# A change to a kernel

A Trainium2 kernel in raw Bass. Each change is traced through the code before it is run; then its result is given, and at the end why.

## The inputs

From the reference program:

~~~python
kernel_name = 'mk_adaln_attn_ffn_d1_seqx_r4_bd2cd5'
~~~

The reference program's inputs, by name, type and shape:

~~~text
x: float32 [16, 256, 256]
itok_B_0_8: int32 [16]
itok_B_0_15: int32 [16]
L0_cond_W1: float32 [10, 256, 64]
L0_cond_b1: float32 [10, 64]
L0_cond_W2: float32 [10, 64, 256]
L0_cond_b2: float32 [10, 256]
L0_cond_gamma: float32 [10, 256]
L0_cond_beta: float32 [10, 256]
L0_attn_segment_pos: int32 [2, 512]
L0_attn_Wq: float32 [256, 256]
L0_attn_Wk: float32 [16, 256]
L0_attn_Wv: float32 [16, 256]
L0_attn_Wf: float32 [256, 256]
L0_attn_bf: float32 [256]
L0_cond2_fc1_w: float32 [1024, 256]
L0_cond2_fc1_b: float32 [1024]
L0_cond2_fc2_w: float32 [192, 1024]
L0_cond2_fc2_b: float32 [192]
L0_cond2_experts_w: float32 [16, 64, 1024]
L0_cond2_experts_b: float32 [16, 64]
L0_ffn_w1_w: float32 [1024, 256]
L0_ffn_w1_s: float32 [1024]
L0_ffn_w2_w: float32 [1024, 256]
L0_ffn_w2_s: float32 [1024]
L0_ffn_h1_w: float32 [1024, 1024]
L0_ffn_h1_s: float32 [1024]
L0_ffn_h2_w: float32 [1024, 1024]
L0_ffn_h2_s: float32 [1024]
L0_ffn_w3_w: float32 [256, 1024]
L0_ffn_w3_s: float32 [256]
~~~

## The kernel

This version passes the check below. Parts that the changes do not touch are left out, as marked.

~~~python
from contextlib import ExitStack
import numpy as np
import concourse.bass as bass
from concourse import mybir
F32 = mybir.dt.float32
F32R = mybir.dt.float32r
BF16 = mybir.dt.bfloat16
I32 = mybir.dt.int32
U16 = mybir.dt.uint16
ALU = mybir.AluOpType
ACT = mybir.ActivationFunctionType
AX = mybir.AxisListType
P = 128
B, T, D = 16, 256, 256
KD = D // P
NT = T // P
TOK = B * T
# ... lines 18 to 23 left out
KH = HID // P
# ... lines 25 to 28 left out
HEAD = 1
HEAD_STARTED = "xa_split expert_split y_ready yc_split out_ready unit_mm act_ready y_stored x1_stored x1_out out_stored c12_ready low_step".split()
TW = 512
TILES = TOK // TW
# ... lines 33 to 40 left out
CHUNKS = 2 * KB
A11, A12, A22, S1, S2, S3, S4, A21 = range(8)
STORED = 7
FACTORS = (A11, A12, S2, S3, A22, S1, S4)
# ... lines 45 to 51 left out
CHECKED = CHUNKS + W_PIECES
# ... lines 53 to 70 left out
def build(nc, x_t, x_tok, lang, expert, cond_w1, cond_w2, cond_vec, w_qv, w_k, w_f, b_f, ident_d, mask_d, key_row_d,
          fc1_w, fc1_b, fc2_w, fc2_b, exp_w, exp_b, ffn_d, hid_d, ffn_s, out_t):
    ctx = ExitStack()
    with ctx:
# ... lines 75 to 105 left out
        for name in """
# ... lines 107 to 109 left out
                keys_hi keys_low q_hi q_low q_again keys_moved values_moved
# ... lines 111 to 115 left out
                unit_mm raw_ready hi_ready act_ready y_ready y_stored
                comb_made comb_checked comb_stored low_step bits_max bits_summed flag_ready
# ... lines 118 to 122 left out
        comb_loaded = [sem(f"comb_loaded_{i}") for i in range(2)]
# ... lines 124 to 147 left out
        values_new = sb("values_new", [P, NT, 32], F32, one)
# ... lines 149 to 179 left out
        fc2b_lo = sb("fc2b_lo", [P, KH, BT, P], F32R, two)
# ... lines 181 to 201 left out
        def is_first(n):
            return isinstance(n, int) and n == 0
# ... lines 204 to 215 left out
        def _(sp):
            def load_front(n):
                l = sp.value_load(lang[0:1, bass.ds(n, 1)], min_val=0, max_val=L - 1)
                if not is_first(n):
                    sp.wait_ge(s["adapted_mm"], n)
                sp.dma_start(xt[:, :, :], x_t[:, :, bass.ds(n * T, T)]).then_inc(s["front_loaded"], 16)
                if is_first(n):
# ... lines 223 to 225 left out
                if not is_first(n):
# ... lines 227 to 231 left out
            def load_resid(b):
                if not is_first(b):
# ... lines 234 to 252 left out
            def load_expert(t, ids):
                if t:
                    sp.wait_ge(s["expert_split"], HEAD + BT * t)
                for j, e in enumerate(ids):
                    sp.dma_start(exp_raw[:, j], exp_w[bass.ds(e, 1)].rearrange("a p k h -> p (a k) h")).then_inc(s["expert_loaded"], 16)
            def load_expert_bias(t, ids):
# ... lines 259 to 261 left out
                for j, e in enumerate(ids):
# ... lines 263 to 272 left out
            def load_w(pair, j):
                if j >= W_RING:
                    sp.wait_ge(s["h_mm"], KB * (2 * PRODUCTS * pair + (j - W_RING) // 2 + 1))
                elif pair:
# ... lines 277 to 301 left out
            for c in range(2):
                sp.dma_start(comb[c][:, A11:A11 + 3, :], hid_d[c, :, 0:3, :]).then_inc(comb_loaded[c % 2], 16)
                sp.dma_start(comb[c][:, A21, :], hid_d[c, :, 3, :]).then_inc(comb_loaded[c % 2], 16)
# ... lines 305 to 343 left out
            for t in range(1, TILES - 1):
# ... lines 345 to 349 left out
            sp.wait_ge(s["xa_split"], HEAD + TILES)
            sp.wait_ge(s["y_stored"], HEAD + 16)
            sp.dma_start(yc[:, :, :], y_scratch[:, :, 0:TW]).then_inc(s["yc_loaded"], 16)
            sp.wait_ge(s["comb_stored"], 16 * CHUNKS)
            sp.wait_ge(s["comb_checked"], CHUNKS)
# ... lines 355 to 358 left out
            store_y(TILES - 1)
            sp.wait_ge(s["y_stored"], HEAD + 16 * TILES)
# ... lines 361 to 374 left out
            sp.wait_ge(s["out_stored"], HEAD + 16 * TILES)
        @block.gpsimd
        def _(pool):
# ... lines 378 to 387 left out
            def rstd_of(n):
                pool.wait_ge(s["veps_ready"], n + 1)
                if isinstance(n, int) and n == 0:
                    pool.wait_ge(s["const_made"], 5)
                nc.gpsimd.tensor_tensor(rstd[:, :], veps[:, :], half[:, :], ALU.pow).then_inc(s["rstd_ready"], 1)
            def high_again(n, t):
                pool.wait_ge(s["q_hi"], NT * n + t + 1)
                settle(pool, "pool_settled")
                nc.gpsimd.tensor_copy(q_parts[:, t, :, 2 * HD:3 * HD], q_parts[:, t, :, 0:HD]).then_inc(s["q_again"], 1)
            def move_keys(n, odd, late):
                pool.wait_ge(s["keys_low"], n + 1)
                pool.wait_ge(s["keys_out"], n + 1)
                if late:
                    pool.wait_ge(s["score_mm"], UNITS * (n - 1))
                settle(pool, "pool_settled")
                for par in range(2):
                    nc.gpsimd.tensor_scalar(keys[odd][:, par, :], keys_new[:, :].bitcast(F32), key_row[:, 1 + par:2 + par], None,
                                            ALU.mult).then_inc(s["keys_moved"], 1)
            def move_values(n, odd, late):
                pool.wait_ge(s["qv_out"], NT * (n + 1))
                if late:
                    pool.wait_ge(s["late_mm"], n - 1)
                settle(pool, "pool_settled")
                nc.gpsimd.tensor_copy(values[odd][:, :, :], values_new[:, :, :]).then_inc(s["values_moved"], 1)
            def causal(b, f):
                pool.wait_ge(s["exp_done"], UNITS * b + 2 * f + 2)
                settle(pool, "pool_settled")
                first = score_fill(f)[0]
                v = p1[:, first // 4] if f in LATE else p0[:, first // 2]
                v = v.rearrange("p a c t -> p (a c) t")[:, :, 0:P]
# ... lines 418 to 423 stand in the diff
                    causal(b, 0)
# ... lines 425 to 452 stand in the diff
            high_again(0, 1)
            all_iterations(pool, iteration)
# ... lines 455 to 461 stand in the diff
                settle(pool, "pool_settled")
                for j in range(BT):
                    nc.gpsimd.tensor_copy(fc2b_hi[:, :, j, SHARED - P:P], exp_raw[:, j]).then_inc(s["expert_hi"], 1)
# ... lines 465 to 474 stand in the diff
        def _(act):
            def hidden(n):
                act.wait_ge(s["hidden_mm"], n + 1)
                nc.scalar.activation(h_t[0:A, :], side[0][0:A, 0:T], ACT.Relu, bias=vec[0:A, 4:5]).then_inc(s["hidden_out"], 1)
            def affine(n):
                act.wait_ge(s["norm_t_mm"], n + 1)
                for k in range(KD):
                    last = nc.scalar.activation(norm_t[:, k, :], side[0][:, k * T:(k + 1) * T], ACT.Identity,
                                                bias=vec[:, 2 + k:3 + k], scale=vec[:, k:k + 1])
                last.then_inc(s["norm_t_out"], 1)
            def queries_out(n, odd, t, j):
                act.wait_ge(s["q_t_mm"], 4 * n + 2 * t + j + 1)
                nc.scalar.activation(q_t[odd][:, 4 * j:4 * (j + 1), t * P:(t + 1) * P], ring[j][:, :].rearrange("p (c t) -> p c t", c=4),
                                     ACT.Copy).then_inc(s["q_t_out"], 1)
            def exponential(b, u):
                act.wait_ge(s["score_mm"], UNITS * b + u + 1)
                f, par = u // 2, u % 2
                first = score_fill(f)[0]
                dst = p1[:, first // 4, par] if f in LATE else p0[:, first // 2, par]
                nc.scalar.activation(dst.rearrange("p c t -> p (c t)"), score_bank[par][:, :], ACT.Exp).then_inc(s["exp_done"], 1)
            def products_out(b, late):
                act.wait_ge(s["late_mm" if late else "early_mm"], b + 1)
                g = 2 if late else 0
                nc.scalar.activation(pv[:, g:g + 2, :], ring[0 if late else 1][:, :].rearrange("p (g t) -> p g t", g=2),
                                     ACT.Copy).then_inc(s["late_out" if late else "early_out"], 1)
            def attention_out(b):
                act.wait_ge(s["att_t_mm"], b + 1)
                nc.scalar.activation(att_t[:, :, :], side[1][:, :].rearrange("p (k t) -> p k t", k=KD), ACT.Copy).then_inc(s["att_t_out"], 1)
            def maxima_out(n):
                act.wait_ge(s["max_t_mm"], n + 1)
                if not is_first(n):
                    act.wait_ge(s["maxima_moved"], 64 * n)
                nc.scalar.activation(m_t[:, :], max_bank[1][0:4 * NP, 0:T], ACT.Copy).then_inc(s["max_t_out"], 1)
            def iteration(b, odd, front, maxima, softmax, tail):
                if maxima:
                    queries_out(b + 1, 1 - odd, 0, 0)
                    queries_out(b + 1, 1 - odd, 0, 1)
                if front:
# ... lines 513 to 516 left out
                if softmax:
                    for u in range(0, 4):
                        exponential(b, u)
                if maxima:
                    queries_out(b + 1, 1 - odd, 1, 0)
                    queries_out(b + 1, 1 - odd, 1, 1)
                if softmax:
                    for u in range(4, 8):
                        exponential(b, u)
                if front:
# ... lines 527 to 529 left out
                if softmax:
                    for u in range(8, 12):
                        exponential(b, u)
                if maxima:
                    maxima_out(b + 1)
                if maxima and not front:
# ... lines 536 to 538 left out
            def load_chunk(c):
                act.wait_ge(s["comb_stored"], 16 * (c - 1))
                act.wait_ge(s["comb_checked"], c - 1)
                act.dma_start(comb[c % 2][:, A11:A11 + 3, :], hid_d[c, :, 0:3, :]).then_inc(comb_loaded[c % 2], 16)
                act.dma_start(comb[c % 2][:, A21, :], hid_d[c, :, 3, :]).then_inc(comb_loaded[c % 2], 16)
            def finish_chunk(c):
                act.wait_ge(s["comb_made"], 4 * (c + 1))
                layer, k = divmod(c, KB)
                if c:
                    act.wait_ge(s["comb_stored"], 16 * c)
                act.dma_start(hid_scratch[layer, :, :, k, :].rearrange("s p c -> p s c"), comb[c % 2][:, 0:STORED, :]).then_inc(s["comb_stored"], 16)
                if c:
                    act.wait_ge(s["comb_checked"], c)
                if c > 1:
                    act.wait_ge(s["low_step"], HEAD + c - 1)
                nc.scalar.activation(junk[:, :], low_halves(comb[c % 2][:, 0:STORED, :].rearrange("p s c -> p (s c)")), ACT.Copy,
                                     accum_out=low_sums[:, c:c + 1]).then_inc(s["comb_checked"], 1)
            def check_piece(t):
                act.wait_ge(s["comb_checked"], t + 2)
                nc.scalar.activation(junk[:, 0:PIECE], low_halves(ffn_w[:, t * PIECE:(t + 1) * PIECE]), ACT.Copy,
                                     accum_out=low_sums[:, t + CHUNKS:t + CHUNKS + 1]).then_inc(s["low_step"], 1)
            act.wait_ge(s["front_loaded"], 80)
            hidden(0)
            affine(0)
            all_iterations(act, iteration)
            act.wait_ge(s["ffn_loaded"], 16)
            def cond2_tile(t):
                for m in range(KH):
                    if t == 0 and m == 0:
# ... lines 568 to 574 stand in the diff
                    act.wait_ge(s["unit_mm"], HEAD + (KH + KD) * t + m + 1)
                    if m >= 2:
                        act.wait_ge(s["act_ready"], HEAD + KH * t + m - 1)
                    elif t:
                        act.wait_ge(s["act_ready"], HEAD + KH * t)
                    bank = banks[m % 6 if t else FIRST_BANKS[m]]
                    nc.scalar.activation(g_raw[:, m % 2, :], bank[:, :], ACT.Gelu, bias=fc1_bias[:, m:m + 1]).then_inc(s["raw_ready"], 1)
            for t in range(TILES):
                cond2_tile(t)
                if t < TILES - 1:
                    finish_chunk(t + 1)
                if t < W_PIECES:
                    check_piece(t)
            act.wait_ge(s["raw_ready"], KH * TILES)
            act.sem_inc(s["phase2_over"], 1)
            act.wait_ge(s["phase2_over"], 4)
            def high(pair, o, k):
                run = 2 * pair
                if o >= OP_RING:
                    if o == OPERANDS - 1:
                        act.wait_ge(s["w3_part"], 2 * pair + 1)
                    else:
                        act.wait_ge(s["h_mm"], KB * (2 * PRODUCTS * pair + o - OP_RING + 1))
                elif pair:
                    if o == 1:
                        act.wait_ge(s["w3_part"], 2 * pair)
                    else:
                        act.wait_ge(s["out_mm"], 2 * KD * (pair - 1) + (KD if o == 0 else 2 * KD))
                if o == 0:
                    act.wait_ge(s["prod_ready"], 2 * KH * pair + 0 * KB + k + 1)
                elif o == 1:
                    act.wait_ge(s["prod_ready"], 2 * KH * pair + 1 * KB + k + 1)
                elif o == P3:
                    act.wait_ge(s["prod_ready"], 2 * KH * pair + 3 * KB + k + 1)
                elif o % PRODUCTS == P6 and o < 2 * PRODUCTS:
                    act.wait_ge(s["t2_ready"], KB * (run + o // PRODUCTS) + k + 1)
                elif o % PRODUCTS == P7 and o < 2 * PRODUCTS:
                    act.wait_ge(s["t3_ready"], KB * (run + o // PRODUCTS) + k + 1)
                elif o % PRODUCTS == P4 and o < 2 * PRODUCTS:
                    act.wait_ge(s["t4_ready"], KB * (run + o // PRODUCTS) + k + 1)
                elif o % PRODUCTS == P5 and o < 2 * PRODUCTS:
                    act.wait_ge(s["t1_ready"], KB * (run + o // PRODUCTS) + k + 1)
                elif o in (PRODUCTS, 2 * PRODUCTS):
                    act.wait_ge(s["x11_ready"], KB * (run + o // PRODUCTS - 1) + k + 1)
                elif o in (PRODUCTS + 1, 2 * PRODUCTS + 1):
                    act.wait_ge(s["x21_ready"], KB * (run + o // PRODUCTS - 1) + k + 1)
                elif o in (PRODUCTS + P3, 2 * PRODUCTS + 2):
# ... lines 622 to 635 left out
            def hidden_layer(pair, layer):
# ... lines 637 to 642 left out
                def gelu(block, row, m, src, made):
                    nc.scalar.activation(x_blk[:, at[block], m], src, ACT.Gelu, scale=sc[:, KB * row + m:KB * row + m + 1]).then_inc(s[made], 1)
# ... lines 645 to 693 left out
        def _(dve):
            def add_adapted(n):
                dve.wait_ge(s["adapted_mm"], n + 1)
                nc.vector.tensor_tensor(u[:, :, :], side[1][:, :].rearrange("p (t d) -> p t d", t=NT), xtok[:, :, :], ALU.add).then_inc(s["u_out"], 1)
# ... lines 698 to 705 left out
                nc.vector.tensor_scalar(veps[:, :], moments[:, :, 1], EPS, None, ALU.add).then_inc(s["veps_ready"], 1)
            def normalise(n):
                dve.wait_ge(s["rstd_ready"], n + 1)
                for t in range(NT):
                    nc.vector.tensor_scalar(norm[:, t, :], u[:, t, :], moments[:, t, 0:1], rstd[:, t:t + 1],
                                            ALU.subtract, ALU.mult).then_inc(s["norm_ready"], 1)
            def keys_of(n):
                dve.wait_ge(s["keys_mm"], n + 1)
                if not is_first(n):
                    dve.wait_ge(s["keys_moved"], 2 * n)
                src = side[0]
                nc.vector.tensor_scalar(keys_new[:, :], src[:, 0:T], key_row[:, 0:1], None, ALU.add).then_inc(s["keys_hi"], 1)
                dve.wait_ge(s["keys_hi"], n + 1)
                nc.vector.tensor_tensor(keys_new[32:64, :], src[32:64, 0:T], keys_new[32:64, :].bitcast(F32), ALU.subtract).then_inc(s["keys_low"], 1)
                nc.vector.tensor_tensor(keys_new[96:128, :], src[96:128, 0:T], keys_new[96:128, :].bitcast(F32), ALU.subtract).then_inc(s["keys_out"], 1)
            def queries_of(n, t):
                dve.wait_ge(s["qv_mm"], NT * n + t + 1)
                if not is_first(n):
                    dve.wait_ge(s["values_moved"], n)
# ... lines 725 to 728 left out
                nc.vector.scalar_tensor_tensor(out=q_parts[:, t, :, HD:2 * HD].bitcast(F32R), in0=q, scalar=QSCALE, in1=q_parts[:, t, :, 0:HD],
                                               op0=ALU.mult, op1=ALU.subtract).then_inc(s["q_low"], 1)
# ... lines 731 to 737 left out
            def split_fc1(k):
                dve.wait_ge(s["raw_loaded"], 64)
                nc.vector.tensor_copy(fc1_hi[:, k, :], fc1_raw[:, k, :]).then_inc(s["fc1_hi_made"], 1)
                dve.wait_ge(s["fc1_hi_made"], k + 1)
                nc.vector.tensor_tensor(fc1_lo[:, k, :], fc1_raw[:, k, :], fc1_hi[:, k, :].bitcast(F32), ALU.subtract).then_inc(s["fc1_split"], 1)
            def split_maxima(b):
                dve.wait_ge(s["max_out"], UNITS * (b + 1))
                nm = neg_max[:, :, :, :].rearrange("p t c a -> p t a c")
                nc.vector.tensor_copy(m2[:, :, :, 0, :].bitcast(F32R), nm).then_inc(s["m2_hi"], 1)
                dve.wait_ge(s["m2_hi"], b + 1)
                nc.vector.tensor_tensor(m2[:, :, :, 1, :].bitcast(F32R), nm, m2[:, :, :, 0, :], ALU.subtract).then_inc(s["m2_ready"], 1)
            def attention(b, t):
                dve.wait_ge(s["pv_t_mm"], NT * b + t + 1)
                o = side[t][:, :].rearrange("p (h c) -> p h c", h=NH)
                nc.vector.reciprocal(recip[:, t, :], o[:, :, HD]).then_inc(s["recip_done"], 1)
                dve.wait_ge(s["recip_done"], NT * b + t + 1)
                nc.vector.tensor_tensor(att[:, t, :].rearrange("p (h c) -> p h c", h=NH), o[:, :, 0:HD],
                                        recip[:, t, :].rearrange("p (h c) -> p h c", c=1).broadcast_to([P, NH, HD]), ALU.mult).then_inc(s["att_out"], 1)
            def add_residual(b):
                dve.wait_ge(s["resid_loaded"], 16 * (b + 1))
                dve.wait_ge(s["x1_stored"], HEAD + 16 * b)
                dve.wait_ge(s["proj_mm"], b + 1)
                for m in range(KD):
                    nc.vector.scalar_tensor_tensor(out=x1[:, m, :], in0=side[0][:, m * T:(m + 1) * T], scalar=bf[:, m:m + 1], in1=resid[:, m, :],
                                                   op0=ALU.add, op1=ALU.add).then_inc(s["x1_out"], 1)
            def iteration(b, odd, front, maxima, softmax, tail):
                if not tail:
                    split_fc1(b + 1)
                if maxima:
                    maximum(b + 1, 0)
# ... lines 768 to 773 stand in the diff
                if tail:
                    attention(b - 1, 0)
                if maxima:
                    maximum(b + 1, 4)
                if tail:
                    attention(b - 1, 1)
                if maxima:
                    maximum(b + 1, 5)
                if front:
                    normalise(b + 2)
                if maxima:
                    for u in range(6, 10):
                        maximum(b + 1, u)
                if front:
                    keys_of(b + 2)
                if maxima:
                    maximum(b + 1, 10)
                    maximum(b + 1, 11)
                    split_maxima(b + 1)
                if front:
                    queries_of(b + 2, 0)
                if tail:
# ... lines 796 to 806 stand in the diff
                dve.wait_ge(s["score_mm"], UNITS * (B - 1))
                dve.wait_ge(s["qv_mm"], NT * B)
                for j in range(BT):
                    nc.vector.tensor_copy(fc2b_hi[:, :, j, 0:SHARED - P], fc2_raw[:, :, P:SHARED]).then_inc(s["fc2_hi_made"], 1)
                dve.wait_ge(s["fc2_hi_made"], BT)
                for j in range(BT):
                    nc.vector.tensor_tensor(fc2b_lo[:, :, j, 0:SHARED - P], fc2_raw[:, :, P:SHARED], fc2b_hi[:, :, j, 0:SHARED - P].bitcast(F32),
                                            ALU.subtract).then_inc(s["fc2_split"], 1)
            def split_fc2a():
                nc.vector.tensor_copy(fc2a_hi[:, :, :], fc2_raw[:, :, 0:P]).then_inc(s["fc2_hi_made"], 1)
                dve.wait_ge(s["fc2_hi_made"], 1 + BT)
                nc.vector.tensor_tensor(fc2a_lo[:, :, :], fc2_raw[:, :, 0:P], fc2a_hi[:, :, :].bitcast(F32), ALU.subtract).then_inc(s["fc2_split"], 1)
            def split_x(t):
                dve.wait_ge(s["xa_loaded"], 16 * (t + 1))
                if not is_first(t):
                    dve.wait_ge(s["unit_mm"], HEAD + (KH + KD) * (t - 1) + KH)
                nc.vector.tensor_copy(xa_hi[:, :, :], xa[:, :, :]).then_inc(s["xa_hi"], 1)
                dve.wait_ge(s["xa_hi"], t + 1)
                nc.vector.tensor_tensor(xa_lo[:, :, :], xa[:, :, :], xa_hi[:, :, :].bitcast(F32), ALU.subtract).then_inc(s["xa_split"], 1)
            nc.vector.memset(w1c[:, :, :], 0.0).then_inc(s["row_made"], 1)
            nc.vector.memset(h_t[A:A + 1, :], 1.0).then_inc(s["row_made"], 1)
            dve.wait_ge(s["front_loaded"], 80)
            add_adapted(0)
            normalise(0)
            dve.wait_ge(s["const_made"], 5)
            dve.wait_ge(s["const_loaded"], 112)
            keys_of(0)
            queries_of(0, 0)
            queries_of(0, 1)
            all_iterations(dve, iteration)
            def y_low(t):
                dve.wait_ge(s["yc_hi"], t + 1)
                nc.vector.tensor_tensor(yc_lo[:, t % 2], yc[:, :, :], yc_hi[:, t % 2].bitcast(F32), ALU.subtract).then_inc(s["yc_split"], 1)
            def split_first_y():
                dve.wait_ge(s["yc_loaded"], 16)
                dve.wait_ge(s["unit_mm"], HEAD + (KH + KD) * (TILES - 1) + KH)
                nc.vector.tensor_copy(yc_hi[:, 0], yc[:, :, :]).then_inc(s["yc_hi"], 1)
                y_low(0)
            def fold_low():
                dve.wait_ge(s["comb_checked"], CHUNKS)
                dve.wait_ge(s["low_step"], HEAD + W_PIECES)
                nc.vector.tensor_reduce(low_top[:, :], low_sums[:, :], AX.X, ALU.max).then_inc(s["low_step"], 1)
                dve.wait_ge(s["low_step"], HEAD + W_PIECES + 1)
                nc.vector.tensor_scalar(low_bits[:, :], low_top[:, :], 1.0, None, ALU.min).then_inc(s["bits_max"], 1)
            def cond2_tile(t, more):
                if not more:
                    fold_low()
                for m in range(KH):
                    dve.wait_ge(s["raw_ready"], KH * t + m + 1)
# ... lines 856 to 865 stand in the diff
                else:
                    dve.wait_ge(s["bits_summed"], 1)
                    nc.vector.tensor_copy(low_count[:, :], banks[2][0:1, 0:1]).then_inc(s["flag_ready"], 1)
                    split_first_y()
                dve.wait_ge(s["bias_loaded"], 16 * (1 + BT) + 16 * BT * (t + 1))
                if not is_first(t):
                    dve.wait_ge(s["y_stored"], HEAD + 16 * t)
                dve.wait_ge(s["unit_mm"], HEAD + (KH + KD) * t + KH + 1)
                nc.vector.tensor_scalar(y[:, 0, :], banks[6][:, :], fc2_bias[:, 0:1], None, ALU.add).then_inc(s["y_ready"], 1)
                dve.wait_ge(s["unit_mm"], HEAD + (KH + KD) * t + KH + 2)
                for j in range(BT):
                    nc.vector.tensor_scalar(y[:, 1, j * T:(j + 1) * T], banks[7][:, j * T:(j + 1) * T], fc2_bias[:, 1 + j:2 + j], None, ALU.add).then_inc(s["y_ready"], 1)
            cond2_tile(0, True)
            with dve.Fori(1, TILES - 1) as t:
                cond2_tile(t, True)
            cond2_tile(TILES - 1, False)
            dve.wait_ge(s["y_ready"], HEAD + 3 * TILES)
            dve.wait_ge(s["flag_ready"], 1)
            dve.sem_inc(s["phase2_over"], 1)
            dve.wait_ge(s["phase2_over"], 4)
            def low(pair, o, k):
                dve.wait_ge(s["op_hi"], KB * (OPERANDS * pair + o) + k + 1)
                nc.vector.tensor_tensor(op_lo[:, o % OP_RING, k], x_blk[:, operand_home(o), k], op_hi[:, o % OP_RING, k].bitcast(F32),
                                        ALU.subtract).then_inc(s["op_ready"], 1)
            def gated(pair, half, m):
                n = 2 * KH * pair + KH * half + m
                dve.wait_ge(s["sil_ready"], n + 1)
                dve.wait_ge(s["in_mm"], 2 * n + 2)
# ... lines 894 to 896 left out
            def hidden_layer(pair, layer):
# ... lines 898 to 900 left out
                for k in range(KB):
# ... lines 902 to 905 left out
                    nc.vector.tensor_tensor(x_blk[:, at["t1"], k], x_blk[:, at["b12"], k], x_blk[:, at["b11"], k], ALU.subtract).then_inc(s["t1_ready"], 1)
                for k in range(KB):
# ... lines 908 to 912 left out
                    nc.vector.tensor_tensor(x_blk[:, at["t2"], k], x_blk[:, at["b22"], k], x_blk[:, at["t1"], k], ALU.subtract).then_inc(s["t2_ready"], 1)
                for k in range(KB):
                    low(pair, o + P6, k)
                    nc.vector.tensor_tensor(x_blk[:, at["t3"], k], x_blk[:, at["b22"], k], x_blk[:, at["b12"], k], ALU.subtract).then_inc(s["t3_ready"], 1)
                for k in range(KB):
                    nc.vector.tensor_tensor(x_blk[:, at["t4"], k], x_blk[:, at["b21"], k], x_blk[:, at["t2"], k], ALU.subtract).then_inc(s["t4_ready"], 1)
                    low(pair, o + P7, k)
                for m in range(KB):
# ... lines 921 to 923 left out
                    nc.vector.tensor_tensor(u2[:, m, :], banks[4 + m][:, :], u2[:, m, :], ALU.add).then_inc(s["u2_ready"], 1)
                for m in range(KB):
# ... lines 926 to 928 left out
                    nc.vector.tensor_tensor(u3[:, m, :], banks[m][:, :], u2[:, m, :], ALU.add).then_inc(s["u3_ready"], 1)
                if layer == 0 and pair < PAIRS - 1:
                    y_low(2 * pair + 2)
                for m in range(KB):
# ... lines 933 to 936 left out
                    nc.vector.tensor_tensor(x_blk[:, at["c21"], m], banks[4 + m][:, :], u3[:, m, :], ALU.add).then_inc(s["c21_ready"], 1)
                for m in range(KB):
                    low(pair, o + PRODUCTS, m)
                    product_done(P5, m)
                    nc.vector.tensor_tensor(x_blk[:, at["c22"], m], banks[m][:, :], u3[:, m, :], ALU.add).then_inc(s["c22_ready"], 1)
                for m in range(KB):
                    low(pair, o + PRODUCTS + 1, m)
                    product_done(P3, m)
                    nc.vector.tensor_tensor(x_blk[:, at["c12"], m], banks[m][:, :], u2[:, m, :], ALU.add).then_inc(s["c12_ready"], 1)
            for pair in range(PAIRS):
# ... lines 947 to 950 left out
                if pair == 0:
                    dve.wait_ge(s["y_stored"], HEAD + 16 * TILES)
# ... lines 953 to 963 left out
                for half in range(2):
                    if pair or half:
                        dve.wait_ge(s["out_stored"], HEAD + 16 * (2 * pair + half))
                    for m in range(KD):
                        dve.wait_ge(s["out_mm"], KD * (2 * pair + half) + m + 1)
                        nc.vector.scalar_tensor_tensor(out=outs[:, m, :], in0=banks[4 + 2 * half + m][:, :], scalar=SC_W3[:, m:m + 1], in1=resid2[:, half, m, :],
                                                       op0=ALU.mult, op1=ALU.add).then_inc(s["out_ready"], 1)
        @block.tensor
        def _(pe):
            mm = nc.tensor.matmul
            def adapter_in(n, tail):
                pe.wait_ge(s["front_loaded"], 80 * (n + 1))
                if not is_first(n):
# ... lines 977 to 982 left out
            def adapter_out(n):
                pe.wait_ge(s["hidden_out"], n + 1)
                if not is_first(n):
# ... lines 986 to 1002 left out
            def project_queries(n, t, tail):
# ... lines 1004 to 1006 left out
                elif not is_first(n):
# ... lines 1008 to 1012 left out
            def queries_transposed(n, t, j, tail):
# ... lines 1014 to 1018 left out
                elif tail and (t, j) == (1, 0):
                    pe.wait_ge(s["late_out"], n - 1)
                elif t == 1:
# ... lines 1022 to 1026 left out
            def max_scores(n, odd, u):
# ... lines 1028 to 1034 left out
                elif u == 1 and not is_first(n):
                    pe.wait_ge(s["max_t_out"], n)
                elif u >= 2:
# ... lines 1038 to 1049 left out
            def scores(b, odd, u):
                if u == 0:
                    pe.wait_ge(s["maxima_moved"], 64 * (b + 1))
                if u >= 2 or not is_first(b):
# ... lines 1054 to 1058 left out
            def products(b, odd, late, maxima):
                pe.wait_ge(s["masked"], FILLS * b + (6 if late else 3))
                if maxima:
# ... lines 1062 to 1064 left out
                if not late:
                    pe.wait_ge(s["values_moved"], b + 1)
# ... lines 1067 to 1079 left out
            def products_transposed(b, t, front):
                if t == 0:
                    pe.wait_ge(s["early_out"], b + 1)
                    pe.wait_ge(s["late_out"], b + 1)
                    if front:
# ... lines 1085 to 1087 left out
                elif front:
# ... lines 1089 to 1101 left out
            def project_out(b, front):
                pe.wait_ge(s["att_t_out"], b + 1)
                if front:
# ... lines 1105 to 1109 left out
            def hidden_tile(bank, m):
                cols = slice(m * P, (m + 1) * P)
                passes = [(w, v, k) for w, v in ((fc1_hi, xa_hi), (fc1_hi, xa_lo), (fc1_lo, xa_hi)) for k in range(KD)]
                for i, (w, v, k) in enumerate(passes):
                    last = mm(bank, w[:, k, cols], v[:, k, :], start=i == 0, stop=i == len(passes) - 1)
                last.then_inc(s["unit_mm"], 1)
            def first_tile(m):
                if m == 0:
                    pe.wait_ge(s["fc1_split"], KD)
                    pe.wait_ge(s["xa_split"], HEAD + 1)
                    pe.wait_ge(s["max_out"], UNITS * B)
                elif m == 1:
                    pe.wait_ge(s["max_t_out"], B)
                elif m in (2, 3):
                    pe.wait_ge(s["exp_done"], UNITS * B + m - 3)
                elif m in (4, 5):
                    pe.wait_ge(s["raw_ready"], m - 3)
                else:
                    pe.wait_ge(s["late_out" if m == 6 else "early_out"], B)
                hidden_tile(banks[FIRST_BANKS[m]][:, :], m)
            def iteration(b, odd, front, maxima, softmax, tail):
                other = 1 - odd
                if maxima:
                    queries_transposed(b + 1, 0, 0, tail)
                    queries_transposed(b + 1, 0, 1, tail)
                if front:
                    adapter_in(b + 2, tail)
                if maxima:
                    max_scores(b + 1, other, 0)
                    max_scores(b + 1, other, 1)
                if front:
                    adapter_out(b + 2)
# ... lines 1142 to 1147 stand in the diff
                    max_scores(b + 1, other, 2)
                if softmax:
                    scores(b, odd, 1)
                if maxima:
                    max_scores(b + 1, other, 3)
                if softmax:
                    scores(b, odd, 2)
                    scores(b, odd, 3)
# ... lines 1156 to 1163 stand in the diff
                    products_transposed(b - 1, 0, front)
                if maxima:
                    max_scores(b + 1, other, 4)
                if softmax:
                    scores(b, odd, 5)
                if tail:
                    products_transposed(b - 1, 1, front)
                if maxima:
                    max_scores(b + 1, other, 5)
                if softmax:
                    scores(b, odd, 6)
                if maxima:
                    max_scores(b + 1, other, 6)
                if softmax:
                    scores(b, odd, 7)
                if maxima:
                    max_scores(b + 1, other, 7)
                if front:
# ... lines 1182 to 1189 stand in the diff
                    scores(b, odd, 8)
                if maxima:
                    max_scores(b + 1, other, 9)
                if front:
                    project_keys(b + 2)
                if softmax:
                    scores(b, odd, 9)
                if maxima:
                    max_scores(b + 1, other, 10)
                    max_scores(b + 1, other, 11)
                if front:
                    project_queries(b + 2, 0, tail)
                if tail:
                    project_out(b - 1, front)
                if softmax:
                    scores(b, odd, 10)
                    scores(b, odd, 11)
                if maxima:
                    maxima_transposed(b + 1)
                if front:
                    project_queries(b + 2, 1, tail)
            pe.wait_ge(s["row_made"], 2)
            adapter_in(0, False)
            adapter_out(0)
            pe.wait_ge(s["const_loaded"], 112)
            pe.wait_ge(s["const_made"], 5)
            pe.wait_ge(s["ident_made"], 1)
            norm_transposed(0, False)
            project_keys(0)
            project_queries(0, 0, False)
            project_queries(0, 1, False)
            all_iterations(pe, iteration)
            products(B - 1, 1, False, False)
            first_tile(2)
            products(B - 1, 1, True, False)
            first_tile(3)
# ... lines 1226 to 1235 stand in the diff
                    pe.wait_ge(s["xa_split"], HEAD + t + 1)
                    for m in range(KH):
                        if m == 0:
                            pe.wait_ge(s["raw_ready"], KH * t)
                        elif m == 2:
                            pe.wait_ge(s["x1_out"], HEAD + KD * B)
                        elif m >= 6:
                            pe.wait_ge(s["raw_ready"], KH * t + m - 5)
                        hidden_tile(banks[m % 6][:, :], m)
                if not more:
                    pe.wait_ge(s["raw_ready"], KH * t + 3)
                    pe.wait_ge(s["bits_max"], 1)
                    mm(banks[2][0:1, 0:1], low_bits[:, :], ones[:, :], start=True, stop=True).then_inc(s["bits_summed"], 1)
                pe.wait_ge(s["y_ready"], HEAD + (1 + BT) * t)
                pe.wait_ge(s["fc2_split"], 1 + BT)
                for k in range(KH):
                    pe.wait_ge(s["act_ready"], HEAD + KH * t + k + 1)
                    for i, (w, v) in enumerate(((fc2a_hi, g_hi), (fc2a_hi, g_lo), (fc2a_lo, g_hi))):
                        last = mm(banks[6][:, :], w[:, k, :], v(k), start=k == 0 and i == 0, stop=k == KH - 1 and i == 2)
                last.then_inc(s["unit_mm"], 1)
                pe.wait_ge(s["expert_split"], HEAD + BT * (t + 1))
                for j in range(BT):
                    for k in range(KH):
                        for i, (w, v) in enumerate(((fc2b_hi, g_hi), (fc2b_hi, g_lo), (fc2b_lo, g_hi))):
                            last = mm(banks[7][:, j * T:(j + 1) * T], w[:, k, j, :], v(k)[:, j * T:(j + 1) * T],
                                      start=k == 0 and i == 0, stop=k == KH - 1 and i == 2)
                last.then_inc(s["unit_mm"], 1)
            cond2_tile(0, True)
            with pe.Fori(1, TILES - 1) as t:
                cond2_tile(t, True)
            cond2_tile(TILES - 1, False)
            pe.wait_ge(s["flag_ready"], 1)
            pe.sem_inc(s["phase2_over"], 1)
            def ffn(dt):
# ... lines 1270 to 1278 left out
                def product(pair, layer, i):
# ... lines 1280 to 1283 left out
                    for m, k in order:
                        if k == 0:
# ... lines 1286 to 1290 left out
                            elif i == P2:
                                pe.wait_ge(s["p1_out"], KB * run + m + 1)
                            elif i == P6 and m == 0:
# ... lines 1294 to 1297 left out
                            elif i == P7:
                                pe.wait_ge(s["x11_ready"], KB * run + m + 1)
                            elif i == P4:
                                pe.wait_ge(s["u2_ready"], KB * run + m + 1)
                            elif i == P5:
                                pe.wait_ge(s["u3_ready"], KB * run + m + 1)
                            elif i == P3:
# ... lines 1305 to 1316 left out
                def last_layer(pair, half):
                    for n in range(KH):
# ... lines 1319 to 1321 left out
                        for m in range(KD):
# ... lines 1323 to 1327 left out
                            elif n == KB - 1 and m == KD - 1:
                                last.then_inc(s["w3_part"], 1)
                with pe.Fori(0, PAIRS) as pair:
                    for half in range(2):
                        pe.wait_ge(s["yc_split"], HEAD + 2 * pair + half + 1)
                        for m in range(KH):
# ... lines 1334 to 1336 left out
                            elif n == 2:
                                pe.wait_ge(s["y_ready"], HEAD + (1 + BT) * TILES)
                                pe.wait_ge(s["out_ready"], HEAD + 2 * KD * pair)
                            elif n >= 4:
# ... lines 1341 to 1360 left out
def kernel(**inputs):
# ... lines 1362 to 1404 left out
    a["hid_d"] = np.stack([hid[:, j, :, :, i] for i, j in ((0, 0), (0, 1), (1, 1), (1, 0))], 3).reshape(CHUNKS, P, 4, HALF)
# ... lines 1406 to 1417 left out
~~~

## The check

Each version is built for the chip and then run in the instruction-level simulator with its race detector on. The run must end, and the outputs must be finite and agree with the reference within bounds. A version can fail by a data race, a semaphore race, a deadlock, NaN or inf, wrong values, a read of memory that it has not written, or a refusal by the build. The simulator fills memory that was never written with NaN and refuses most reads of bytes that still belong to an earlier tile.

## Change 1, to the kernel above

~~~diff
--- before.py
+++ after.py
@@ -418,6 +418,7 @@
                 nc.gpsimd.affine_select(out=v, in_=v, compare_op=ALU.is_ge, fill=0.0, base=0,
                                         pattern=[[0, v.shape[1]], [1, P]], channel_multiplier=-1).then_inc(s["masked"], 1)
             def iteration(b, odd, front, maxima, softmax, tail):
+                last_front, last_maxima = front and isinstance(b, int) and b == B - 3, maxima and not front
                 if maxima:
                     move_values(b + 1, 1 - odd, tail)
                 if softmax:
@@ -425,28 +426,44 @@
                 if front:
                     rstd_of(b + 2)
                 if softmax:
-                    for f in range(1, 4):
-                        causal(b, f)
+                    causal(b, 1)
+                if last_front:
+                    combine(0, 0)
+                elif last_maxima:
+                    combine(0, 3)
+                if softmax:
+                    causal(b, 2)
+                if last_front:
+                    combine(0, 1)
+                elif last_maxima:
+                    combine(1, 0)
+                if softmax:
+                    causal(b, 3)
                 if front:
                     high_again(b + 2, 0)
                 if softmax:
                     causal(b, 4)
                 if front:
                     move_keys(b + 2, odd, softmax)
+                if last_front:
+                    combine(0, 2)
+                elif last_maxima:
+                    combine(1, 1)
                 if softmax:
                     causal(b, 5)
                 if front:
                     high_again(b + 2, 1)
-                if maxima and not front:
-                    combine(0)
-            def combine(c):
-                pool.wait_ge(comb_loaded[c % 2], 32 * (c // 2 + 1))
+                if last_maxima:
+                    combine(1, 2)
+                    combine(1, 3)
+            def combine(c, i):
+                if i:
+                    pool.wait_ge(s["comb_made"], 4 * c + i)
+                else:
+                    pool.wait_ge(comb_loaded[c % 2], 32 * (c // 2 + 1))
+                out, in0, in1, op = [(S1, A21, A22, ALU.add), (S2, S1, A11, ALU.subtract), (S3, A11, A21, ALU.subtract), (S4, A12, S2, ALU.subtract)][i]
                 w = comb[c % 2]
-                made = [(S1, A21, A22, ALU.add), (S2, S1, A11, ALU.subtract), (S3, A11, A21, ALU.subtract), (S4, A12, S2, ALU.subtract)]
-                for i, (out, in0, in1, op) in enumerate(made):
-                    if i:
-                        pool.wait_ge(s["comb_made"], 4 * c + i)
-                    nc.gpsimd.tensor_tensor(w[:, out, :], w[:, in0, :], w[:, in1, :], op).then_inc(s["comb_made"], 1)
+                nc.gpsimd.tensor_tensor(w[:, out, :], w[:, in0, :], w[:, in1, :], op).then_inc(s["comb_made"], 1)
             rstd_of(0)
             move_keys(0, 0, False)
             high_again(0, 0)
@@ -455,7 +472,7 @@
             pool.wait_ge(s["q_t_mm"], 4 * B)
             pool.wait_ge(s["score_mm"], UNITS * (B - 1))
             pool.wait_ge(s["qv_mm"], NT * B)
-            def cond2_tile(t, more):
+            def cond2_tile(t):
                 pool.wait_ge(s["expert_loaded"], 16 * BT * (t + 1))
                 if t:
                     pool.wait_ge(s["unit_mm"], HEAD + (KH + KD) * t)
@@ -465,10 +482,12 @@
                 pool.wait_ge(s["expert_hi"], BT * (t + 1))
                 for j in range(BT):
                     nc.gpsimd.tensor_tensor(fc2b_lo[:, :, j, SHARED - P:P], exp_raw[:, j], fc2b_hi[:, :, j, SHARED - P:P].bitcast(F32), ALU.subtract).then_inc(s["expert_split"], 1)
-                if more:
-                    combine(t + 1)
+                if t + 2 < CHUNKS:
+                    pool.wait_ge(s["act_ready"], HEAD + KH * (t + 1))
+                    for i in range(4):
+                        combine(t + 2, i)
             for t in range(TILES):
-                cond2_tile(t, t < TILES - 1)
+                cond2_tile(t)
             pool.wait_ge(s["expert_split"], HEAD + BT * TILES)
             pool.sem_inc(s["phase2_over"], 1)
         @block.scalar
@@ -568,7 +587,7 @@
                         products_out(B - 1, False)
                     elif t == 0 and m == 2:
                         products_out(B - 1, True)
-                    elif t == 0 and m == 4:
+                    elif t == 0 and m == 5:
                         attention_out(B - 1)
                     if m == 3 and t + 2 < CHUNKS:
                         load_chunk(t + 2)
@@ -768,6 +787,11 @@
                     maximum(b + 1, 1)
                 if front:
                     add_adapted(b + 2)
+                elif maxima:
+                    split_x(0)
+                else:
+                    split_fc2b()
+                    split_fc2a()
                 if maxima:
                     maximum(b + 1, 2)
                     maximum(b + 1, 3)
@@ -796,11 +820,6 @@
                     add_residual(b - 1)
                 if front:
                     queries_of(b + 2, 1)
-                if maxima and not front:
-                    split_x(0)
-                if not maxima:
-                    split_fc2b()
-                    split_fc2a()
             def split_fc2b():
                 dve.wait_ge(s["fc2_loaded"], 16)
                 dve.wait_ge(s["q_t_mm"], 4 * B)
@@ -856,10 +875,10 @@
                     nc.vector.tensor_copy(g_hi(m), g_raw[:, m % 2, :]).then_inc(s["hi_ready"], 1)
                     dve.wait_ge(s["hi_ready"], KH * t + m + 1)
                     nc.vector.tensor_tensor(g_lo(m), g_raw[:, m % 2, :], g_hi(m).bitcast(F32), ALU.subtract).then_inc(s["act_ready"], 1)
-                    if is_first(t) and m == 1:
+                    if is_first(t) and m == 2:
                         attention(B - 1, 0)
                         attention(B - 1, 1)
-                    if is_first(t) and m == 4:
+                    if is_first(t) and m == 5:
                         add_residual(B - 1)
                 if more:
                     split_x(t + 1)
@@ -1142,6 +1161,9 @@
                 if tail:
                     products(b - 1, other, False, maxima)
                     products(b - 1, other, True, maxima)
+                if softmax and not maxima:
+                    first_tile(0)
+                    first_tile(1)
                 if softmax:
                     scores(b, odd, 0)
                 if maxima:
@@ -1156,8 +1178,6 @@
                 if maxima:
                     queries_transposed(b + 1, 1, 0, tail)
                     queries_transposed(b + 1, 1, 1, tail)
-                if softmax and not maxima:
-                    first_tile(0)
                 if softmax:
                     scores(b, odd, 4)
                 if tail:
@@ -1182,8 +1202,6 @@
                     norm_transposed(b + 2, tail)
                 if tail:
                     attention_transposed(b - 1)
-                if softmax and not maxima:
-                    first_tile(1)
                 if maxima:
                     max_scores(b + 1, other, 8)
                 if softmax:
@@ -1226,10 +1244,10 @@
             products_transposed(B - 1, 0, False)
             products_transposed(B - 1, 1, False)
             first_tile(4)
+            first_tile(5)
             attention_transposed(B - 1)
-            first_tile(5)
+            first_tile(6)
             project_out(B - 1, False)
-            first_tile(6)
             first_tile(7)
             def cond2_tile(t, more):
                 if not is_first(t):
~~~

### Trace

1. The diff, in order.
 - Pool `iteration`: adds `last_front` and `last_maxima`, unrolls the `causal` loop, and spreads the steps of `combine` between fills (`comb`, `comb_loaded`, `comb_made`).
 - Pool `combine(c, i)`: one step per call.
 - Pool `cond2_tile(t)`: combines chunk t+2 behind an `act_ready` wait.
 - ACT: `attention_out(B - 1)` moves from m=4 to m=5.
 - DVE `iteration`: `split_x(0)`, `split_fc2b` and `split_fc2a` move earlier.
 - DVE `cond2_tile`: `attention(B - 1, *)` moves behind m=2 and `add_residual(B - 1)` behind m=5.
 - PE: `first_tile(0)` and `(1)` precede `scores(B - 1, 0)`; in the tail, `first_tile(5)` and `(6)` each move ahead by one place.

2. Does each chunk get exactly four steps, in order? B=16, TILES=4096/512=8, and the last finish is chunk 7, so CHUNKS=8. At b=13: combine(0,0), (0,1), (0,2), with waits comb_made 1 and 2. At b=14: (0,3) waits 3, (1,0) waits comb_loaded[1]>=32, then (1,1), (1,2), (1,3) wait 5, 6, 7. The total is 8. Tile t=0 makes chunk 2 (waits 9, 10, 11), t=3 makes chunk 5, and t=5 makes chunk 7 and reaches 32. t=6 and 7 fail `t + 2 < CHUNKS`. ACT waits `4 * (c + 1)`, with maximum 32, so the counts agree.

3. Is b=13 a Python integer? If it were a loop register, combine(0,0) would never be issued, and combine(0,3) would wait for 3 for ever. `all_iterations` is left out. Full iterations are b=1..13, thirteen of them. Parity is passed as `odd`, so a loop over pairs would cover twelve and leave one peeled. Whether that one is 13 is not printed. The test names it deliberately, but nothing shown proves it, so this stays a residual risk.

4. Can a new combine overwrite bytes in use? For c=0 and 1 the S slots have no earlier chunk in them. For c=2, ACT issues `load_chunk(2)` at t=0, m=3 after comb_stored>=16 and comb_checked>=1. Those mean that chunk 0 was stored and read. Pool waits `comb_loaded[0]` >= 64: 32 from SP plus 32 from ACT. At c=7 it waits comb_loaded[1] >= 128, which is four loads of 32. The full count means that both DMAs landed, as the Trainium skill's page "DMA: Bandwidth & Descriptors" requires. S2 reads S1 behind comb_made 4c+1, and S4 reads S2 behind 4c+3. The omitted comb_made wait at i=0 costs nothing, since S1 reads only loaded slots.

5. Does the new `act_ready` wait close a circle? Pool at t waits HEAD+8(t+1), thus 9 at t=0 and 49 at t=5. DVE makes it from `raw_ready` in tile t, for which ACT needs no chunk beyond t+1. PE's `expert_split` wait for tile t is met by Pool before the new wait. ACT's `finish_chunk(t + 1)` needs combine(t+1), issued in the previous Pool tile, or at b=14 for chunk 1. No circle appears. `load_chunk(t + 2)` at m=3 needs comb_stored 16(t+1), and finish_chunk(t) came at the end of the previous tile.

6. The tail of phase one, run by hand.
 - ACT: early products out, gelu 0, gelu 1, late products out, gelu 2, 3, 4, `attention_out`, gelu 5, 6, 7.
 - PE: early products, tile 2, late products, tile 3, two transposes, tiles 4 and 5, attention transpose, tile 6, project, tile 7.
 - DVE: g for 0, 1, 2, attention, g for 3, 4, 5, residual, g for 6, 7.
 Gelu 4 needs act_ready HEAD+3, which DVE gives before attention. Attention needs the transposes, which PE reaches before tile 4. Tile 4 waits raw_ready 1 and tile 5 waits 2, both early. `attention_out` needs the attention transpose, behind tile 5, and DVE's attention. Gelu 5 needs tile 5, already issued. `project_out` needs att_t_out, given ahead of gelu 5. The residual after g 5 needs proj_mm, whose producer waits on nothing later. There is no deadlock.

7. Do the PSUM banks stay clean? Tile 0 waits max_out 192, and tile 1 waits max_t_out 16. Both are produced in b=14, ahead of anything that PE must do in b=15. The ACT and DVE reads of those banks are over by then. Tiles 4 and 5 wait for gelu 0 and 1, the readers of the reused banks, if FIRST_BANKS (left out) pairs them so. Of act_ready, the y matmul of t=0 waits only HEAD+1 at k=0. PE has already passed `project_out`, hence att_t_out, hence gelu 0 to 4 are complete. That was gelu 0 to 3 before, so this ordering became stronger. The side banks are unmoved in order: attention reads them behind pv_t_mm, and the attention transpose follows att_out.

8. Do tiles 0 and 1 read prepared operands? fc1 splits come in iterations b=-1 and 0, and tile 0 waits `fc1_split` KD. `split_x(0)` is now in the b=14 branch (`elif maxima`), before PE's b=15 wait on xa_split HEAD+1. It still waits xa_loaded 16, and its data are batches 0 and 1. Could SP queue that load behind the store of batch 13, which DVE now makes later? SP lines 305 to 343 are left out, so this cannot be closed or shown.

9. `split_fc2b` now runs in b=15 before attention(14). Its waits remain: q_t_mm 64, score_mm 180, qv_mm 32, all reached by PE by the end of b=14 without b=15 work. Is there an alias that attention(14) used to protect, such as values read by products(14)? score_mm 180 does not cover those products. The three explicit waits name queries, keys and normalised rows as the buffers to guard; the addresses are left out. `fc2_split` still totals 3, and `fc2_loaded` has the same SP uncertainty as step 8.

10. Does writing g for m=2 before attention(15), and g for m=4 before att_t_out, hit an old buffer? Raw_ready 3 implies late_out(16), so every product read of p0, p1 and values is over. pv, att and att_t could still be live, and the homes of g_hi are left out. Nothing printed places them there. x1 is guarded by x1_stored, and `att` reuse by PE order ahead of pv_t_mm.

11. Legality: Pool's operands stay in SBUF, and no dtype or shape is new. `combine` is defined before the first call of `iteration`. The unrolled `causal` order is 1, 2, 3 as before, so `masked` still counts one per fill.

12. Weighing: counts, chunk reuse and the moved tail all close. The riskiest access is the y matmul's first write to bank 6 at t=0, closed by `project_out` waiting att_t_out behind the gelus. What is left open is the peeling of b=13, SP's load order and the overlays, none shown to fail. The forecast is a pass.

Verdict before the run: it passes the check (chance of passing: 70 in 100).

### Result

The version failed with a data race.

~~~text
RaceCondition: Single-core race (core 0)
WRITE(fc2b_lo) without proper synchronization with prior op READ(values_new) which is Pool instruction #194, but this WRITE is only synchronized with Pool instructions through #193.
Prior Instruction I-1347 :  PL TensorCopy out=[dt.float32@values1_set:[[64, 128], [1, 64]]] in=[dt.float32@values_new_set:[[64, 128], [1, 64]]]  update:S[values_moved]++1
Current Instruction I-4123 : DVE TensorTensor out=[dt.float32r@fc2b_lo_set+128:[[2048, 128], [256, 8], [1, 64]]] in=[dt.float32@fc2_raw_set+128:[[1536, 128], [192, 8], [1, 64]], dt.float32@fc2b_hi_set+128:[[2048, 128], [256, 8], [1, 64]]] op=AluOpType.subtract  update:S[fc2_split]++1
~~~

## Trying a fix

The message pairs Pool #194, the values_new to values1 copy of `move_values(15, ...)` in b=14, with DVE I-4123, the j=1 fc2b_lo subtraction of `split_fc2b`. The tensors share bytes. The early `else:` call set it off. Score_mm 180, q_t_mm 64 and qv_mm 32 need no move of values 15; the one printed PE wait for it is in `products(15)`. Formerly `attention(14)` came first: pv_t_mm needs late_out 15, hence late_mm 15, hence masked 90, after Pool's copy. Step 9 asked about this protection but named only values read by `products(14)`. A repair must wait for values_moved 16. Late_mm 15 additionally restores the order behind `products(14)`, for likely overlays on values0. Both belong in `split_fc2b`, which also precedes `split_fc2a`, so the early placement stays.

~~~diff
--- before.py
+++ after.py
@@ -826,4 +826,6 @@
                 dve.wait_ge(s["score_mm"], UNITS * (B - 1))
                 dve.wait_ge(s["qv_mm"], NT * B)
+                dve.wait_ge(s["values_moved"], B)
+                dve.wait_ge(s["late_mm"], B - 1)
                 for j in range(BT):
                     nc.vector.tensor_copy(fc2b_hi[:, :, j, 0:SHARED - P], fc2_raw[:, :, P:SHARED]).then_inc(s["fc2_hi_made"], 1)
~~~

Values_moved 16 orders every fc2b_lo write after Pool's copy. Pool issues it early in b=14, behind qv_out 32 and late_mm 14. PE issues `products(14)` at the head of b=15, and its masked count 90 needs no DVE work from b=15, so neither wait closes a circle. The remaining risk is another overlay that `attention(14)` or `add_residual(14)` protected, such as pv or x1, or a separate fault in the moved first tiles. Chance of passing: 77 in 100.

The patched version passed the check.

The pass confirms the lost order: with the two waits the race is gone at the early placement. The patched version was not run on a chip. Late_mm 15 also implies that copy through masked, so the text before the run was too strict in saying that a repair must wait for values_moved 16. The further purpose of late_mm 15, an overlay on values0, guesses at left-out addresses. It gives up any overlap of the split with `products(14)`. By the printed code either one orders the reported pair, so the need for both is not shown.

## Why change 1 failed

A write into shared bytes needs an order behind each engine's earlier reads and writes of them. `attention(14)` had supplied Pool's, through the fill that follows the copy behind `settle`. The Trainium skill's "Trainium Architecture — The Big Picture" says that engines synchronise only through semaphores and that unsynchronised access to one memory is a real hazard, so a chip could copy corrupted values for batch 15 (not run).

The trace in hindsight. Step 9 was at the right hunk and went wrong. It asked what `attention(14)` used to protect, but tried only "values read by products(14)" and then leaned on the buffers that the three waits name. It never listed which Pool reads completed only behind the removed chain.

The printed code gives the entry that counts. Pool's b=14 opens with `move_values(b + 1, 1 - odd, tail)`, whose source is declared in `one`, while the destination of the split is in `two`. The q_t_mm wait leads back to Pool through the queries, which precede this copy. The overlap itself comes from the message, but the lost ordering was visible before it.

Step 12 passed over it by naming bank 6 as the riskiest access. Step 3's doubt over b=13 is answered by the patched version, which keeps the same `last_front` test and passes. The counts in steps 2 and 5 hold.

To carry over. When a write into a later-phase overlay moves ahead of another operation on its engine, list the waits that operation carried, follow them to each engine's last reads and writes of the earlier-phase buffers that may share the bytes, and check that the waits left still cover every such access.
